# Set-up order: first block hand-over on the vector engine, and the order of row transposes and offset convolutions in the tensor engine's early blocks

A Trainium2 kernel in raw Bass, reviewed for correctness before it was run.

## The reference

~~~python
import numpy as np
import jax
import jax.numpy as jnp
def _softmax(x, axis=-1):
    return jax.nn.softmax(x, axis=axis)
def _gelu(x):
    return jax.nn.gelu(x, approximate=True)
def _silu(x):
    return jax.nn.silu(x)
def _sigmoid(x):
    return jax.nn.sigmoid(x)
def _layernorm(x, axis=-1, eps=1e-5):
    m = jnp.mean(x, axis=axis, keepdims=True)
    v = jnp.var(x, axis=axis, keepdims=True)
    return (x - m) / jnp.sqrt(v + eps)
def _scatter_add(tgt, idx, src, axis=0):
    return tgt.at[idx].add(src)
def _segment_sum(src, seg, n):
    return jax.ops.segment_sum(src, seg, n)
kernel_name = 'mk_conv_seq_d1_conv_nchw256_4ba7ab'
def setup_inputs(seed: int = 0):
    np.random.seed(seed)
    _w = jnp.asarray
    def _rec_inputs():
        import jax
        import jax.numpy as jnp
        _gk = jax.random.key(seed)
        x = 1.648e-05 + 1 * jax.random.normal(jax.random.fold_in(_gk, 1), (4, 256, 96, 96), jnp.float32)
        return x
    x = _rec_inputs()
    def _L0_conv_setup():
        import jax, jax.numpy as jnp
        import numpy as np
        N, CIN, COUT, H, W = (4, 256, 256, 96, 96)
        K = 9
        EPS = 1e-05
        def _conv3x3(x, w):
            return jax.lax.conv_general_dilated(x, w, window_strides=(1, 1), padding=((1, 1), (1, 1)), dimension_numbers=('NCHW', 'OIHW', 'NCHW'))
        def _bilinear_sample(img, sy, sx):
            y0 = jnp.floor(sy)
            x0 = jnp.floor(sx)
            wy1 = sy - y0
            wx1 = sx - x0
            wy0 = 1.0 - wy1
            wx0 = 1.0 - wx1
            def gather(yi, xi):
                valid = (yi >= 0) & (yi < H) & (xi >= 0) & (xi < W)
                yc = jnp.clip(yi, 0, H - 1).astype(jnp.int32)
                xc = jnp.clip(xi, 0, W - 1).astype(jnp.int32)
                v = img[:, yc, xc]
                return v * valid[None].astype(img.dtype)
            out = gather(y0, x0) * (wy0 * wx0)[None] + gather(y0, x0 + 1) * (wy0 * wx1)[None] + gather(y0 + 1, x0) * (wy1 * wx0)[None] + gather(y0 + 1, x0 + 1) * (wy1 * wx1)[None]
            return out
        key = jax.random.key(seed)
        ks = jax.random.split(key, 9)
        x = jax.random.normal(ks[0], (N, CIN, H, W), dtype=jnp.float32)
        w_off = jax.random.normal(ks[1], (27, CIN, 3, 3), dtype=jnp.float32) * 0.01
        b_off = jax.random.normal(ks[2], (27,), dtype=jnp.float32) * 0.1
        w = jax.random.normal(ks[3], (COUT, CIN, 3, 3), dtype=jnp.float32) * (1.0 / np.sqrt(CIN * 9))
        gamma = 1.0 + 0.1 * jax.random.normal(ks[4], (COUT,), dtype=jnp.float32)
        beta = 0.1 * jax.random.normal(ks[5], (COUT,), dtype=jnp.float32)
        mean = 0.1 * jax.random.normal(ks[6], (COUT,), dtype=jnp.float32)
        var = jax.random.uniform(ks[7], (COUT,), dtype=jnp.float32, minval=0.5, maxval=1.5)
        return {'x': x, 'w_off': w_off, 'b_off': b_off, 'w': w, 'gamma': gamma, 'beta': beta, 'mean': mean, 'var': var}
    _L0_conv_all = _L0_conv_setup()
    _L0_conv_in = {k: v for k, v in _L0_conv_all.items() if k in ('w_off', 'b_off', 'w', 'gamma', 'beta', 'mean', 'var', )}
    del _L0_conv_all
    return {
        "x": x,
        "L0_conv_w_off": _L0_conv_in["w_off"],
        "L0_conv_b_off": _L0_conv_in["b_off"],
        "L0_conv_w": _L0_conv_in["w"],
        "L0_conv_gamma": _L0_conv_in["gamma"],
        "L0_conv_beta": _L0_conv_in["beta"],
        "L0_conv_mean": _L0_conv_in["mean"],
        "L0_conv_var": _L0_conv_in["var"],
    }
def reference(x, L0_conv_w_off, L0_conv_b_off, L0_conv_w, L0_conv_gamma, L0_conv_beta, L0_conv_mean, L0_conv_var):
    import jax
    import jax.numpy as jnp
    def _L0_conv_ref(x, w_off, b_off, w, gamma, beta, mean, var):
        import jax, jax.numpy as jnp
        import numpy as np
        N, CIN, COUT, H, W = (4, 256, 256, 96, 96)
        K = 9
        EPS = 1e-05
        def _conv3x3(x, w):
            return jax.lax.conv_general_dilated(x, w, window_strides=(1, 1), padding=((1, 1), (1, 1)), dimension_numbers=('NCHW', 'OIHW', 'NCHW'))
        def _bilinear_sample(img, sy, sx):
            y0 = jnp.floor(sy)
            x0 = jnp.floor(sx)
            wy1 = sy - y0
            wx1 = sx - x0
            wy0 = 1.0 - wy1
            wx0 = 1.0 - wx1
            def gather(yi, xi):
                valid = (yi >= 0) & (yi < H) & (xi >= 0) & (xi < W)
                yc = jnp.clip(yi, 0, H - 1).astype(jnp.int32)
                xc = jnp.clip(xi, 0, W - 1).astype(jnp.int32)
                v = img[:, yc, xc]
                return v * valid[None].astype(img.dtype)
            out = gather(y0, x0) * (wy0 * wx0)[None] + gather(y0, x0 + 1) * (wy0 * wx1)[None] + gather(y0 + 1, x0) * (wy1 * wx0)[None] + gather(y0 + 1, x0 + 1) * (wy1 * wx1)[None]
            return out
        om = _conv3x3(x, w_off) + b_off[None, :, None, None]
        off_x = om[:, 0:K]
        off_y = om[:, K:2 * K]
        mask = jax.nn.sigmoid(om[:, 2 * K:3 * K])
        ky, kx = jnp.meshgrid(jnp.arange(-1, 2, dtype=jnp.float32), jnp.arange(-1, 2, dtype=jnp.float32), indexing='ij')
        ky = ky.reshape(K)
        kx = kx.reshape(K)
        gy = jnp.arange(H, dtype=jnp.float32)[None, :, None]
        gx = jnp.arange(W, dtype=jnp.float32)[None, None, :]
        sy = off_y + ky[None, :, None, None] + gy[None]
        sx = off_x + kx[None, :, None, None] + gx[None]
        val = jax.vmap(_bilinear_sample)(x, sy, sx)
        val = val * mask[:, None]
        out = jnp.einsum('nckhw,ock->nohw', val, w.reshape(COUT, CIN, K))
        inv = gamma * jax.lax.rsqrt(var + EPS)
        out = out * inv[None, :, None, None] + (beta - mean * inv)[None, :, None, None]
        return jax.nn.relu(out)
    def _gn(v, G=32, eps=1e-5):
        B_, C_, H_, W_ = v.shape
        g = v.reshape(B_, G, C_ // G, H_, W_)
        m = jnp.mean(g, axis=(2, 3, 4), keepdims=True)
        s = jnp.var(g, axis=(2, 3, 4), keepdims=True)
        return ((g - m) / jnp.sqrt(s + eps)).reshape(v.shape)
    def _ln_c(v, eps=1e-6):
        m = jnp.mean(v, axis=1, keepdims=True)
        s = jnp.var(v, axis=1, keepdims=True)
        return (v - m) / jnp.sqrt(s + eps)
    def _ln_t(v, eps=1e-5):
        m = jnp.mean(v, axis=-1, keepdims=True)
        s = jnp.var(v, axis=-1, keepdims=True)
        return (v - m) / jnp.sqrt(s + eps)
    def _to_tokens(v):
        B_, C_, H_, W_ = v.shape
        return v.reshape(B_, C_, H_ * W_).transpose(0, 2, 1)
    def _from_tokens(t, like):
        B_, C_, H_, W_ = like.shape
        return t.transpose(0, 2, 1).reshape(B_, C_, H_, W_)
    x = _L0_conv_ref(x, L0_conv_w_off, L0_conv_b_off, L0_conv_w, L0_conv_gamma, L0_conv_beta, L0_conv_mean, L0_conv_var)
    return x
_drawn_inputs = setup_inputs
def setup_inputs(seed=0):
    import zlib
    import numpy as np
    out = dict(_drawn_inputs(seed))
    spreads = {}
    factors = {}
    for name, (base, spread) in spreads.items():
        noise = np.random.default_rng([zlib.crc32(name.encode()), seed]).standard_normal(out[name].shape)
        drawn = base * np.exp(spread * noise) if base else spread * noise
        out[name] = jnp.asarray(drawn.astype(out[name].dtype))
    for name, factor in factors.items():
        out[name] = (out[name] * factor).astype(out[name].dtype)
    return out
~~~

## The kernel before

This version passed the check below.

~~~python
import numpy as np
import concourse.bass as bass
from concourse import mybir
from contextlib import ExitStack
N, C, O, H, W = 4, 256, 256, 96, 96
TAPS = 9
EPS = 1e-5
P = 128
HALVES = C // P
ROWS = 8
PIX = ROWS * W
VISITS = ROWS // 2
TILES = PIX // P
TRI = 3
GROUPS = TILES // TRI
GPIX = TRI * P
GROWS = GPIX // W
BPI = H // ROWS
BLOCKS = N * BPI
TRIPLES = GROUPS * TAPS
TW = W + 2
TH = H + 1
NOFF = 3 * TAPS
RING = 4
CORNERS = 4
CONV_AT = [(0, 1, 2), (8, 9, 10)]
TURN_AT = (1, 3, 5, 7)
SHIFT_AT = (4, 12)
SUM_AT = (5, 13)
CARRY_AT = 12
TAKE_AT = (7, 15)
COORDS_AT = 16
IDX = TILES * TAPS
WTS = IDX * CORNERS
DXP = 32
def shape_constants():
    ident = np.eye(P, dtype=np.float32)
    sel = np.zeros((3 * DXP, NOFF), np.float32)
    for dx in range(3):
        sel[dx * DXP + np.arange(NOFF), np.arange(NOFF)] = 1.0
    tap = np.arange(TAPS)
    kxy = np.broadcast_to(np.concatenate([tap % 3 - 1, tap // 3 - 1]), (P, 2 * TAPS)).astype(np.float32)
    lane, blk, tile = np.meshgrid(np.arange(P), np.arange(BLOCKS), np.arange(TILES), indexing="ij")
    pix = tile * P + lane
    gxy = np.stack([pix % W, (blk % BPI) * ROWS + pix // W], -1).astype(np.float32)
    return {"ident": ident, "sel": sel, "kxy": np.ascontiguousarray(kxy),
            "gxy": np.ascontiguousarray(gxy.reshape(P, BLOCKS * TILES * 2))}
def build(nc, x, w_off, b_off, w, gamma, beta, mean, var, ident_in, sel_in, kxy_in, gxy_in, out):
    f32, i32, u32 = mybir.dt.float32, mybir.dt.int32, mybir.dt.uint32
    ALU = mybir.AluOpType
    ACT = mybir.ActivationFunctionType
    ds = bass.ds
    tables = [nc.dram_tensor(f"corner_table{n}", (TH * TW, 2 * C), f32, kind="Internal").ap() for n in range(N)]
    ctx = ExitStack()
    with ctx:
        def sb(name, shape, dt=f32):
            return ctx.enter_context(nc.sbuf_tensor(name, shape, dt))
        def pb(name, shape):
            return ctx.enter_context(nc.psum_tensor(name, shape, f32))
        def sem(name):
            return ctx.enter_context(nc.semaphore(name))
        ident = sb("ident", [P, P])
        sel = sb("sel", [3 * DXP, NOFF])
        kxy = sb("kxy", [P, 2 * TAPS])
        gxy = sb("gxy", [P, BLOCKS * TILES * 2])
        zeros = sb("zeros", [P, 2 * C])
        w_cko = sb("w_cko", [P, HALVES * TAPS, O])
        woff_c = sb("woff_c", [P, HALVES * 3, 3 * DXP])
        boff = sb("boff", [P, NOFF])
        bn = sb("bn", [P, 4, HALVES])
        bn_t = sb("bn_t", [P, 4, HALVES])
        bn_scale = sb("bn_scale", [P, HALVES])
        bn_bias = sb("bn_bias", [P, HALVES])
        xbuf = [sb(f"xbuf{i}", [P, HALVES, (ROWS + 2) * W]) for i in range(2)]
        trow = [sb(f"trow{i}", [W, ROWS, C]) for i in range(2)]
        zc = [sb(f"zc{i}", [3 * DXP, GROWS, W]) for i in range(2)]
        om = sb("om", [P, TILES, NOFF])
        mask = sb("mask", [P, TILES, TAPS])
        pos = sb("pos", [P, TILES, 2, TAPS])
        pos_i = sb("pos_i", [P, TILES, 2, TAPS], i32)
        base = sb("base", [P, TILES, 2, TAPS])
        above = sb("above", [P, TILES, 2, TAPS])
        frac1 = sb("frac1", [P, TILES, 2, TAPS])
        frac0 = sb("frac0", [P, TILES, 2, TAPS])
        my = sb("my", [P, 2, TILES, TAPS])
        idx_all = sb("idx_all", [P, BLOCKS * IDX], u32)
        wts_all = sb("wts_all", [P, BLOCKS * WTS])
        idx_cur = [sb(f"idx_cur{i}", [P, IDX], u32) for i in range(2)]
        wts_cur = [sb(f"wts_cur{i}", [P, WTS]) for i in range(2)]
        corners = sb("corners", [P, RING, TRI, CORNERS * C])
        val = [sb(f"val{i}", [P, TRI, C]) for i in range(2)]
        val_c = [sb(f"val_c{i}", [P, HALVES, GPIX]) for i in range(2)]
        out_sb = [sb(f"out_sb{i}", [P, HALVES, GPIX]) for i in range(2)]
        acc = [pb(f"acc{i}", [P, 512]) for i in range(HALVES)]
        vt = [pb(f"vt{i}", [P, HALVES, 512]) for i in range(2)]
        zo = pb("zo", [P, 512])
        xt = pb("xt", [P, 2, C])
        zo_early = [zo, acc[0]]
        xt_early = [xt[:, :, :], acc[1][:, :].rearrange("p (r c) -> p r c", r=2)]
        w_bank = [vt[k // 2][:, k % 2, :] for k in range(4)]
        flat_ring = corners[:, :, :, :].rearrange("p r t c -> p (r t c)")
        w_raw = flat_ring[:, 0:HALVES * C * TAPS].rearrange("p (h c k) -> p h c k", h=HALVES, k=TAPS)
        woff_raw = flat_ring[0:NOFF, HALVES * C * TAPS:(HALVES + 1) * C * TAPS].rearrange("p (c k) -> p c k", k=TAPS)
        loaded_conv = sem("loaded_conv")
        loaded_small = sem("loaded_small")
        loaded_w = sem("loaded_w")
        filled = sem("filled")
        padded = sem("padded")
        woff_done = sem("woff_done")
        w_turned = sem("w_turned")
        woff_copied = sem("woff_copied")
        w_copied = sem("w_copied")
        bn_root = sem("bn_root")
        setup_step = sem("setup_step")
        setup_done = sem("setup_done")
        x_loaded = [sem(f"x_loaded{i}") for i in range(2)]
        carried = sem("carried")
        xt_ready = sem("xt_ready")
        xt_free = sem("xt_free")
        rows_free = sem("rows_free")
        table_written = sem("table_written")
        z_ready = sem("z_ready")
        z_free = sem("z_free")
        zc_ready = sem("zc_ready")
        om_ready = sem("om_ready")
        om_full = sem("om_full")
        mask_ready = sem("mask_ready")
        math_step = sem("math_step")
        cur_ready = sem("cur_ready")
        gathered = [[sem(f"gathered{i}_{j}") for j in range(TRI)] for i in range(RING)]
        turns = sem("turns")
        product = sem("product")
        mixed = sem("mixed")
        transposed = sem("transposed")
        evicted = sem("evicted")
        multiplied = sem("multiplied")
        acc_free = sem("acc_free")
        out_free = sem("out_free")
        stored = [sem(f"stored{i}") for i in range(GROUPS)]
        MIX = 3 * TRI
        W_BANKS = HALVES * TAPS // 2
        block = ctx.enter_context(nc.Block())
        x_v = x.rearrange("n (h c) r w -> n c h (r w)", c=P)
        out_v = out.rearrange("n (h o) r w -> n o h (r w)", o=P)
        table_v = [t.rearrange("(y x) (d c) -> x y d c", x=TW, d=2) for t in tables]
        @block.sync
        def _(sp):
            def load_rows(img, i):
                buf, done = xbuf[i % 2], x_loaded[i % 2]
                src = x_v[ds(img, 1)].rearrange("n c h r -> (n c) h r")
                first = (i * ROWS - 1) * W
                zero_row = zeros[:, 0:HALVES * W].rearrange("p (h w) -> p h w", h=HALVES)
                if i == 0:
                    sp.dma_start(buf[:, :, 0:W], zero_row).then_inc(done, 16)
                    sp.dma_start(buf[:, :, W:], src[:, :, 0:(ROWS + 1) * W]).then_inc(done, 16)
                elif i == BPI - 1:
                    sp.dma_start(buf[:, :, 2 * W:(ROWS + 1) * W], src[:, :, first + 2 * W:]).then_inc(done, 16)
                    sp.dma_start(buf[:, :, (ROWS + 1) * W:], zero_row).then_inc(done, 16)
                else:
                    for h in range(HALVES):
                        sp.dma_start(buf[:, h, 2 * W:],
                                     src[:, h, first + 2 * W:first + (ROWS + 2) * W]).then_inc(done, 16)
            def write_table(img, a, i):
                t = table_v[img]
                sp.wait_ge(xt_free, 2 + VISITS * (a + 1))
                if a > 0:
                    sp.wait_ge(table_written, 32 * a)
                sp.sem_inc(rows_free, 1)
                y = i * ROWS + 1
                sp.dma_start(t[1:1 + W, y:y + ROWS, 0, :], trow[i % 2][:, :, :]).then_inc(table_written, 16)
                sp.dma_start(t[1:1 + W, y - 1:y - 1 + ROWS, 1, :], trow[i % 2][:, :, :]).then_inc(table_written, 16)
            def load_ahead(img, a, i):
                img = img + (i + 2) // BPI
                if img < N:
                    sp.wait_ge(xt_ready, VISITS * (a + 1))
                    sp.wait_ge(z_ready, 2 * (a + 1))
                    if (i + 2) % BPI == 0:
                        sp.wait_ge(carried, a + 3)
                    load_rows(img, (i + 2) % BPI)
            def store(img, b, i, h):
                g = GROUPS * b + h
                sp.wait_ge(acc_free, g + 2)
                if g > 0:
                    sp.wait_ge(stored[1 - h], 16 * ((g + 1) // 2))
                sp.sem_inc(out_free, 1)
                dst = out_v[ds(img, 1)].rearrange("n o h r -> (n o) h r")
                r0 = i * PIX + h * GPIX
                sp.dma_start(dst[:, :, r0:r0 + GPIX], out_sb[h][:, :, :]).then_inc(stored[h], 16)
            sp.sem_inc(rows_free, 1)
            sp.sem_inc(out_free, 1)
            sp.dma_start(woff_raw, w_off.rearrange("o c a b -> o c (a b)")).then_inc(loaded_conv, 16)
            sp.dma_start(ident[:, :], ident_in).then_inc(loaded_conv, 16)
            sp.wait_ge(filled, 1)
            load_rows(0, 0)
            load_rows(0, 1)
            sp.dma_start(sel[:, :], sel_in).then_inc(loaded_small, 16)
            sp.dma_start(boff[:, :], b_off.rearrange("(a n) -> a n", a=1).broadcast_to([P, NOFF])).then_inc(loaded_small, 16)
            sp.dma_start(kxy[:, :], kxy_in).then_inc(loaded_small, 16)
            sp.dma_start(gxy[:, :], gxy_in).then_inc(loaded_small, 16)
            for j, v in enumerate((gamma, beta, mean, var)):
                sp.dma_start(bn[:, j, :], v.rearrange("(h p) -> p h", p=P),
                             allow_slow_non_contiguous=True).then_inc(loaded_small, 16)
            for h in range(HALVES):
                sp.dma_start(w_raw[:, h], w[h * P:(h + 1) * P].rearrange("o c a b -> o c (a b)")).then_inc(loaded_w, 16)
            for n in range(N):
                t = table_v[n]
                sp.dma_start(t[1:1 + W, 0, 0, :], zeros[0:W, 0:C]).then_inc(padded, 16)
                sp.dma_start(t[1:1 + W, TH - 1, 1, :], zeros[0:W, 0:C]).then_inc(padded, 16)
                for col in (0, TW - 1):
                    sp.dma_start(t[col, :, :, :].rearrange("y d c -> y (d c)"), zeros[0:TH, :]).then_inc(padded, 16)
            for i in range(BPI):
                write_table(0, i, i)
                load_ahead(0, i, i)
            for m in range(N):
                for i in range(BPI):
                    b = m * BPI + i
                    if m + 1 < N:
                        write_table(m + 1, b + BPI, i)
                    store(m, b, i, 0)
                    if m + 1 < N:
                        load_ahead(m + 1, b + BPI, i)
                    store(m, b, i, 1)
            for h in range(GROUPS):
                sp.wait_ge(stored[h], 16 * BLOCKS)
            sp.wait_ge(table_written, 32 * BLOCKS)
            sp.wait_ge(padded, 16 * 4 * N)
        @block.gpsimd
        def _(pool):
            nc.gpsimd.memset(zeros[:, :], 0.0).then_inc(filled, 1)
            nc.gpsimd.memset(woff_c[:, :, :], 0.0).then_inc(filled, 1)
            for v in zc:
                nc.gpsimd.memset(v[:, :, :], 0.0).then_inc(filled, 1)
            pool.wait_ge(padded, 16 * 4 * N)
            pool.wait_ge(w_turned, W_BANKS)
            for m in range(N):
                pool.wait_ge(table_written, 32 * BPI * (m + 1))
                with pool.Fori(0, BPI // 2) as pair:
                    for par in range(2):
                        b = pair * 2 + (m * BPI + par)
                        pool.wait_ge(cur_ready, b + 1)
                        for s in range(TRIPLES):
                            slot, tap, h = (TRIPLES * par + s) % RING, s % TAPS, s // TAPS
                            for j in range(TRI):
                                col = (TRI * h + j) * TAPS + tap
                                pool.wait_ge(mixed, b * (TRIPLES * MIX) + (MIX * s + 7 + j))
                                pool.sem_inc(turns, 1)
                                nc.gpsimd.indirect_dma_start(
                                    out=corners[:, slot, j, :], out_offset=None,
                                    in_=tables[m],
                                    in_offset=bass.IndirectOffsetOnAxis(ap=idx_cur[par][:, col:col + 1], axis=0),
                                ).then_inc(gathered[slot][j], 16)
        @block.scalar
        def _(act):
            def copy_rows(a, par, v, banks):
                if v == 0:
                    act.wait_ge(rows_free, a + 1)
                act.wait_ge(xt_ready, a * VISITS + (v + 1))
                nc.scalar.copy(trow[par][:, 2 * v:2 * v + 2, :], banks[v % len(banks)][0:W, :, :]).then_inc(xt_free, 1)
            def carry_rows(a, par):
                act.wait_ge(x_loaded[1 - par], (a + par) * 16 + 32)
                act.wait_ge(xt_ready, a * VISITS + VISITS)
                act.wait_ge(z_ready, a * 2 + 2)
                nc.scalar.copy(xbuf[par][:, :, 0:2 * W], xbuf[1 - par][:, :, PIX:PIX + 2 * W]).then_inc(carried, 1)
            def sigmoid(a):
                act.wait_ge(om_full, a + 1)
                nc.scalar.activation(mask[:, :, :], om[:, :, 2 * TAPS:3 * TAPS], ACT.Sigmoid).then_inc(mask_ready, 1)
            def first_product(b, par, s):
                slot, tap, h = (TRIPLES * par + s) % RING, s % TAPS, s // TAPS
                t1 = b * TRIPLES + s + 1
                use = (TRIPLES * par + s) // RING + 1
                if s == 0:
                    act.wait_ge(cur_ready, b + 1)
                act.wait_ge(transposed, t1)
                for j in range(TRI):
                    act.wait_ge(gathered[slot][j], (b - par) * (16 * TRIPLES // RING) + 16 * use)
                    col = ((TRI * h + j) * TAPS + tap) * CORNERS
                    nc.scalar.activation(val[s % 2][:, j, :], corners[:, slot, j, 0:C], ACT.Copy,
                                         scale=wts_cur[par][:, col:col + 1]).then_inc(product, 1)
            def evict(b, s):
                t1 = b * TRIPLES + s + 1
                act.wait_ge(transposed, t1 + 2)
                act.wait_ge(multiplied, t1)
                nc.scalar.copy(val_c[s % 2][:, :, :], vt[s % 2][:, :, 0:GPIX]).then_inc(evicted, 1)
            def finish_group(b, h):
                act.wait_ge(multiplied, b * TRIPLES + (TAPS * (h + 1) + 2))
                act.wait_ge(out_free, b * GROUPS + (h + 1))
                nc.scalar.activation(out_sb[h][:, 0, :], acc[0][:, 0:GPIX], ACT.Relu,
                                     bias=bn_bias[:, 0:1], scale=bn_scale[:, 0:1])
                nc.scalar.activation(out_sb[h][:, 1, :], acc[1][:, 0:GPIX], ACT.Relu,
                                     bias=bn_bias[:, 1:2], scale=bn_scale[:, 1:2]).then_inc(acc_free, 1)
            def step_b(b, par, s, with_a, last=False, last_a=False):
                if s + 1 < TRIPLES:
                    first_product(b, par, s + 1)
                elif not last:
                    first_product(b + 1, 1 - par, 0)
                if s == TAPS:
                    finish_group(b, 0)
                evict(b, s)
                if with_a and s - 1 in TURN_AT:
                    copy_rows(b + BPI, par, TURN_AT.index(s - 1), [xt])
                if with_a and s == CARRY_AT and not (last_a and par == 1):
                    carry_rows(b + BPI, par)
                if with_a and s == COORDS_AT:
                    sigmoid(b + BPI)
            def stage_b(b, par, with_a, last, last_a=False):
                for s in range(1, TRIPLES):
                    step_b(b, par, s, with_a, last, last_a)
                if not last:
                    first_product(b + 1, 1 - par, 1)
                    finish_group(b, 1)
                    evict(b + 1, 0)
                else:
                    finish_group(b, 1)
            act.sem_inc(xt_free, 2)
            act.sem_inc(w_copied, 4)
            act.sem_inc(evicted, 2)
            act.sem_inc(acc_free, 1)
            act.sem_inc(carried, 1)
            def early(pair):
                for par in range(2):
                    a = pair * 2 + par
                    for v in range(VISITS):
                        copy_rows(a, par, v, xt_early)
                    carry_rows(a, par)
                    sigmoid(a)
            act.wait_ge(x_loaded[0], 32)
            nc.scalar.copy(xbuf[1][:, :, 0:2 * W], xbuf[0][:, :, PIX:PIX + 2 * W]).then_inc(carried, 1)
            early(0)
            for k in range(W_BANKS):
                act.wait_ge(w_turned, k + 1)
                nc.scalar.copy(w_cko[:, 2 * k:2 * k + 2, :].rearrange("p g o -> p (g o)"),
                               w_bank[k % 4]).then_inc(w_copied, 1)
            act.wait_ge(setup_step, 1)
            nc.scalar.activation(bn_t[:, 1, :], bn_t[:, 0, :], ACT.Sqrt).then_inc(bn_root, 1)
            with act.Fori(1, BPI // 2) as pair:
                early(pair)
            act.wait_ge(setup_done, 1)
            first_product(0, 0, 0)
            step_b(0, 0, 0, False)
            with act.Fori(0, (BLOCKS - BPI) // 2 - 1) as pair:
                for par in range(2):
                    stage_b(pair * 2 + par, par, True, False)
            for par in range(2):
                stage_b(BLOCKS - BPI - 2 + par, par, True, False, last_a=True)
            with act.Fori((BLOCKS - BPI) // 2, BLOCKS // 2 - 1) as pair:
                for par in range(2):
                    stage_b(pair * 2 + par, par, False, False)
            stage_b(BLOCKS - 2, 0, False, False)
            stage_b(BLOCKS - 1, 1, False, True)
        @block.vector
        def _(dve):
            def shift_partials(a, part, bank):
                dve.wait_ge(z_ready, a * 2 + (part + 1))
                z = bank[0:3 * DXP, 0:GPIX].rearrange("p (r w) -> p r w", w=W)
                nc.vector.tensor_copy(zc[part][0:DXP, :, 1:W], z[0:DXP, :, 0:W - 1])
                nc.vector.tensor_copy(zc[part][DXP:2 * DXP, :, :], z[DXP:2 * DXP, :, :])
                nc.vector.tensor_copy(zc[part][2 * DXP:3 * DXP, :, 0:W - 1],
                                      z[2 * DXP:3 * DXP, :, 1:W]).then_inc(zc_ready, 1)
            def take_offsets(a, part, bank):
                dve.wait_ge(om_ready, a * 2 + (part + 1))
                op = nc.vector.tensor_tensor(
                    om[:, TRI * part:TRI * (part + 1), :],
                    bank[:, GPIX:GPIX + TRI * NOFF].rearrange("p (t n) -> p t n", n=NOFF),
                    boff[:, :].unsqueeze(1).broadcast_to([P, TRI, NOFF]), ALU.add)
                op.then_inc(z_free, 1)
            MATH = 18
            def coordinates(a):
                done = [0]
                def step(ins):
                    done[0] += 1
                    ins.then_inc(math_step, 1)
                    dve.wait_ge(math_step, a * MATH + done[0])
                om_xy = om[:, :, 0:2 * TAPS]
                pos_f = pos[:, :, :, :].rearrange("p t d k -> p t (d k)")
                flat = [v[:, :, :, :].rearrange("p t d k -> p (t d k)") for v in (pos, pos_i, base, above, frac1, frac0)]
                pos1, posi1, base1, above1, frac11, frac01 = flat
                grid = gxy[:, ds(a * (TILES * 2), TILES * 2)].rearrange("p (t d) -> p t d", d=2)
                dve.wait_ge(z_free, a * 2 + 4)
                dve.sem_inc(om_full, 1)
                step(nc.vector.tensor_tensor(pos_f, om_xy, kxy[:, :].unsqueeze(1).broadcast_to([P, TILES, 2 * TAPS]), ALU.add))
                step(nc.vector.tensor_tensor(pos[:, :, :, :], pos[:, :, :, :],
                                             grid.unsqueeze(3).broadcast_to([P, TILES, 2, TAPS]), ALU.add))
                step(nc.vector.tensor_scalar(pos1, pos1, -1.0, float(H), ALU.max, ALU.min))
                step(nc.vector.tensor_copy(posi1, pos1))
                step(nc.vector.tensor_copy(base1, posi1))
                step(nc.vector.tensor_tensor(above1, base1, pos1, ALU.is_gt))
                step(nc.vector.tensor_tensor(base1, base1, above1, ALU.subtract))
                step(nc.vector.tensor_scalar(base1, base1, float(H - 1), None, ALU.min))
                step(nc.vector.tensor_tensor(frac11, pos1, base1, ALU.subtract))
                step(nc.vector.tensor_scalar(frac01, frac11, -1.0, 1.0, ALU.mult, ALU.add))
                bx, by = base[:, :, 0, :], base[:, :, 1, :]
                step(nc.vector.tensor_scalar(above[:, :, 0, :], by, float(TW), float(TW + 1), ALU.mult, ALU.add))
                idx = idx_all[:, ds(a * IDX, IDX)].rearrange("p (t k) -> p t k", k=TAPS)
                step(nc.vector.tensor_tensor(idx, above[:, :, 0, :], bx, ALU.add))
                dve.wait_ge(mask_ready, a + 1)
                step(nc.vector.tensor_tensor(my[:, 0], frac0[:, :, 1, :], mask[:, :, :], ALU.mult))
                step(nc.vector.tensor_tensor(my[:, 1], frac1[:, :, 1, :], mask[:, :, :], ALU.mult))
                wq = wts_all[:, ds(a * WTS, WTS)].rearrange("p (t k q) -> p t k q", k=TAPS, q=CORNERS)
                for q in range(CORNERS):
                    fx = (frac0, frac1)[q // 2][:, :, 0, :]
                    step(nc.vector.tensor_tensor(wq[:, :, :, q], my[:, q % 2], fx, ALU.mult))
                assert done[0] == MATH
            def take_block(b, par):
                nc.vector.tensor_copy(idx_cur[par][:, :], idx_all[:, ds(b * IDX, IDX)])
                nc.vector.tensor_copy(wts_cur[par][:, :], wts_all[:, ds(b * WTS, WTS)]).then_inc(cur_ready, 1)
            def mix(b, par, s):
                slot, tap, h = (TRIPLES * par + s) % RING, s % TAPS, s // TAPS
                for q in range(1, CORNERS):
                    for j in range(TRI):
                        if q == 1:
                            dve.wait_ge(product, b * (TRIPLES * TRI) + (TRI * s + j + 1))
                        else:
                            dve.wait_ge(mixed, b * (TRIPLES * MIX) + ((RING + s) * MIX + TRI * (q - 2) + j + 1))
                        col = ((TRI * h + j) * TAPS + tap) * CORNERS + q
                        nc.vector.scalar_tensor_tensor(
                            val[s % 2][:, j, :], corners[:, slot, j, q * C:(q + 1) * C], wts_cur[par][:, col:col + 1],
                            val[s % 2][:, j, :], ALU.mult, ALU.add).then_inc(mixed, 1)
            def stage_b(b, par, with_a, last):
                for s in range(TRIPLES):
                    mix(b, par, s)
                    if with_a and s in SHIFT_AT:
                        shift_partials(b + BPI, SHIFT_AT.index(s), zo)
                    if with_a and s in TAKE_AT:
                        take_offsets(b + BPI, TAKE_AT.index(s), zo)
                    if with_a and s == COORDS_AT:
                        coordinates(b + BPI)
                    if s == 13 and not last:
                        take_block(b + 1, 1 - par)
            dve.sem_inc(z_free, 2)
            dve.sem_inc(mixed, RING * MIX)
            dve.wait_ge(filled, 4)
            dve.wait_ge(woff_done, 1)
            nc.vector.tensor_copy(
                woff_c[:, :, :].rearrange("p g (x n) -> p g x n", x=3)[:, :, :, 0:NOFF],
                vt[0][:, 0, 0:HALVES * TAPS * NOFF].rearrange("p (g x n) -> p g x n", x=3, n=NOFF)).then_inc(woff_copied, 1)
            dve.wait_ge(loaded_small, 16 * 8)
            def early(pair):
                for par in range(2):
                    a = pair * 2 + par
                    for part in range(2):
                        shift_partials(a, part, zo_early[part])
                    for part in range(2):
                        take_offsets(a, part, zo_early[part])
                    coordinates(a)
            early(0)
            steps = [0]
            def step(ins):
                steps[0] += 1
                ins.then_inc(setup_step, 1)
                dve.wait_ge(setup_step, steps[0])
            step(nc.vector.tensor_scalar(bn_t[:, 0, :], bn[:, 3, :], EPS, None, ALU.add))
            dve.wait_ge(bn_root, 1)
            v_e, root, y, t2 = (bn_t[:, j, :] for j in range(4))
            step(nc.vector.reciprocal(y, root))
            step(nc.vector.tensor_tensor(t2, y, y, ALU.mult))
            step(nc.vector.tensor_tensor(t2, t2, v_e, ALU.mult))
            step(nc.vector.tensor_scalar(t2, t2, -0.5, 1.5, ALU.mult, ALU.add))
            step(nc.vector.tensor_tensor(y, y, t2, ALU.mult))
            step(nc.vector.tensor_tensor(bn_scale[:, :], bn[:, 0, :], y, ALU.mult))
            step(nc.vector.tensor_tensor(t2, bn[:, 2, :], bn_scale[:, :], ALU.mult))
            nc.vector.tensor_tensor(bn_bias[:, :], bn[:, 1, :], t2, ALU.subtract).then_inc(setup_done, 1)
            with dve.Fori(1, BPI // 2) as pair:
                early(pair)
            take_block(0, 0)
            with dve.Fori(0, (BLOCKS - BPI) // 2) as pair:
                for par in range(2):
                    stage_b(pair * 2 + par, par, True, False)
            with dve.Fori((BLOCKS - BPI) // 2, BLOCKS // 2 - 1) as pair:
                for par in range(2):
                    stage_b(pair * 2 + par, par, False, False)
            stage_b(BLOCKS - 2, 0, False, False)
            stage_b(BLOCKS - 1, 1, False, True)
        @block.tensor
        def _(pe):
            def convolve(a, par, part, banks, third=None):
                if part == 0 and third in (None, 0):
                    pe.wait_ge(x_loaded[par], (a - par) * 16 + 32)
                    pe.wait_ge(carried, a + 1)
                if third in (None, 0):
                    pe.wait_ge(z_free, a * 2 + (part + 3 - len(banks)))
                for g in range(HALVES * 3) if third is None else (2 * third, 2 * third + 1):
                    half, ky = g // 3, g % 3
                    r = part * GROWS + ky
                    mm = nc.tensor.matmul(banks[part % len(banks)][0:3 * DXP, 0:GPIX], woff_c[:, g, :],
                                          xbuf[par][:, half, r * W:(r + GROWS) * W],
                                          start=(g == 0), stop=(g == HALVES * 3 - 1))
                if third in (None, 2):
                    mm.then_inc(z_ready, 1)
            def turn_rows(a, par, visits, banks):
                for v in visits:
                    pe.wait_ge(xt_free, a * VISITS + (v + 3 - len(banks)))
                    for j in range(2):
                        for half in range(HALVES):
                            r = 2 * v + j + 1
                            mm = nc.tensor.transpose(banks[v % len(banks)][0:W, j, half * P:(half + 1) * P],
                                                     xbuf[par][:, half, r * W:(r + 1) * W], ident[:, :])
                    mm.then_inc(xt_ready, 1)
            def sum_taps(a, part, bank):
                pe.wait_ge(zc_ready, a * 2 + (part + 1))
                zc_f = zc[part][:, :, :].rearrange("p r w -> p (r w)")
                for j in range(TRI):
                    mm = nc.tensor.matmul(bank[:, GPIX + j * NOFF:GPIX + (j + 1) * NOFF],
                                          zc_f[:, j * P:(j + 1) * P], sel[:, :], start=True, stop=True)
                mm.then_inc(om_ready, 1)
            def transpose_values(b, s):
                t1 = b * TRIPLES + s + 1
                pe.wait_ge(evicted, t1)
                for j in range(TRI):
                    pe.wait_ge(mixed, b * (TRIPLES * MIX) + ((RING + s) * MIX + 7 + j))
                    for half in range(HALVES):
                        mm = nc.tensor.transpose(vt[s % 2][:, half, j * P:(j + 1) * P],
                                                 val[s % 2][:, j, half * P:(half + 1) * P], ident[:, :])
                mm.then_inc(transposed, 1)
            def multiply(b, s):
                tap, h = s % TAPS, s // TAPS
                pe.wait_ge(evicted, b * TRIPLES + s + 3)
                if tap == 0:
                    pe.wait_ge(acc_free, b * GROUPS + (h + 1))
                for oh in range(HALVES):
                    for half in range(HALVES):
                        mm = nc.tensor.matmul(acc[oh][:, 0:GPIX],
                                              w_cko[:, half * TAPS + tap, oh * P:(oh + 1) * P],
                                              val_c[s % 2][:, half, :],
                                              start=(tap == 0 and half == 0),
                                              stop=(tap == TAPS - 1 and half == HALVES - 1))
                mm.then_inc(multiplied, 1)
            def stage_b(b, par, with_a, last):
                for s in range(TRIPLES):
                    group_end = s % TAPS == TAPS - 1
                    if group_end:
                        multiply(b, s)
                    if s + 1 < TRIPLES:
                        transpose_values(b, s + 1)
                    elif not last:
                        transpose_values(b + 1, 0)
                    if not group_end:
                        multiply(b, s)
                    for part in range(2):
                        if with_a and s in CONV_AT[part]:
                            convolve(b + BPI, par, part, [zo], CONV_AT[part].index(s))
                    if with_a and s in TURN_AT:
                        turn_rows(b + BPI, par, [TURN_AT.index(s)], [xt])
                    if with_a and s in SUM_AT:
                        sum_taps(b + BPI, SUM_AT.index(s), zo)
            pe.sem_inc(transposed, 2)
            pe.sem_inc(multiplied, 2)
            pe.wait_ge(loaded_conv, 16 * 2)
            for half in range(HALVES):
                for k in range(TAPS):
                    col = (half * TAPS + k) * NOFF
                    mm = nc.tensor.transpose(vt[0][:, 0, col:col + NOFF],
                                             woff_raw[:, half * P:(half + 1) * P, k], ident[0:NOFF, 0:NOFF])
            mm.then_inc(woff_done, 1)
            pe.wait_ge(woff_copied, 1)
            pe.wait_ge(loaded_small, 16 * 8)
            def early(pair):
                for par in range(2):
                    a = pair * 2 + par
                    convolve(a, par, 0, zo_early)
                    convolve(a, par, 1, zo_early)
                    for part in range(2):
                        turn_rows(a, par, (2 * part, 2 * part + 1), xt_early)
                        sum_taps(a, part, zo_early[part])
            early(0)
            pe.wait_ge(loaded_w, 16 * HALVES)
            for k in range(W_BANKS):
                pe.wait_ge(w_copied, k + 1)
                for j in range(2):
                    half, tap = (2 * k + j) // TAPS, (2 * k + j) % TAPS
                    for oh in range(HALVES):
                        col = j * O + oh * P
                        mm = nc.tensor.transpose(w_bank[k % 4][:, col:col + P],
                                                 w_raw[:, oh, half * P:(half + 1) * P, tap], ident[:, :])
                mm.then_inc(w_turned, 1)
            with pe.Fori(1, BPI // 2) as pair:
                early(pair)
            pe.wait_ge(w_copied, 4 + W_BANKS)
            pe.wait_ge(xt_free, 2 + VISITS * BPI)
            pe.wait_ge(z_free, 2 + 2 * BPI)
            transpose_values(0, 0)
            with pe.Fori(0, (BLOCKS - BPI) // 2) as pair:
                for par in range(2):
                    stage_b(pair * 2 + par, par, True, False)
            with pe.Fori((BLOCKS - BPI) // 2, BLOCKS // 2 - 1) as pair:
                for par in range(2):
                    stage_b(pair * 2 + par, par, False, False)
            stage_b(BLOCKS - 2, 0, False, False)
            stage_b(BLOCKS - 1, 1, False, True)
_INS = ["x", "L0_conv_w_off", "L0_conv_b_off", "L0_conv_w", "L0_conv_gamma", "L0_conv_beta",
        "L0_conv_mean", "L0_conv_var"]
def kernel(**inputs):
    import numpy as _np
    import concourse.bacc as _bacc
    from concourse import mybir as _mybir
    from concourse.bass_utils import run_bass_kernel_spmd as _run
    nc = _bacc.Bacc("TRN2", target_bir_lowering=False, num_devices=1)
    arrays, args = {}, []
    given = {name: _np.ascontiguousarray(inputs[name]) for name in _INS}
    for name, a in {**given, **shape_constants()}.items():
        arrays[f"in_{name}"] = a
        args.append(nc.dram_tensor(f"in_{name}", a.shape, _mybir.dt.from_np(a.dtype), kind="ExternalInput").ap())
    out = nc.dram_tensor("out", (N, O, H, W), _mybir.dt.float32, kind="ExternalOutput").ap()
    build(nc, *args, out)
    r = _run(nc, [arrays], core_ids=[0])
    return r.results[0]["out"]
~~~

## The change

The change shortens the path to the first gathers. The vector engine publishes the indices and weights of block 0 before it works through blocks 2 to 11. On the tensor engine the last block of image 0 transposes its rows before its offset convolutions. The corner table of image 0 is then complete sooner, and gathering can begin while the last offsets are still being computed.

~~~diff
--- before.py
+++ after.py
@@ -458,11 +458,11 @@
             step(nc.vector.tensor_tensor(y, y, t2, ALU.mult))
             step(nc.vector.tensor_tensor(bn_scale[:, :], bn[:, 0, :], y, ALU.mult))
             step(nc.vector.tensor_tensor(t2, bn[:, 2, :], bn_scale[:, :], ALU.mult))
             nc.vector.tensor_tensor(bn_bias[:, :], bn[:, 1, :], t2, ALU.subtract).then_inc(setup_done, 1)
+            take_block(0, 0)
             with dve.Fori(1, BPI // 2) as pair:
                 early(pair)
-            take_block(0, 0)
             with dve.Fori(0, (BLOCKS - BPI) // 2) as pair:
                 for par in range(2):
                     stage_b(pair * 2 + par, par, True, False)
             with dve.Fori((BLOCKS - BPI) // 2, BLOCKS // 2 - 1) as pair:
@@ -552,17 +552,19 @@
                                              woff_raw[:, half * P:(half + 1) * P, k], ident[0:NOFF, 0:NOFF])
             mm.then_inc(woff_done, 1)
             pe.wait_ge(woff_copied, 1)
             pe.wait_ge(loaded_small, 16 * 8)
-            def early(pair):
-                for par in range(2):
-                    a = pair * 2 + par
-                    convolve(a, par, 0, zo_early)
-                    convolve(a, par, 1, zo_early)
-                    for part in range(2):
+            def early(a, par, rows_first=False):
+                if rows_first:
+                    turn_rows(a, par, range(VISITS), xt_early)
+                convolve(a, par, 0, zo_early)
+                convolve(a, par, 1, zo_early)
+                for part in range(2):
+                    if not rows_first:
                         turn_rows(a, par, (2 * part, 2 * part + 1), xt_early)
-                        sum_taps(a, part, zo_early[part])
-            early(0)
+                    sum_taps(a, part, zo_early[part])
+            for a in range(2):
+                early(a, a)
             pe.wait_ge(loaded_w, 16 * HALVES)
             for k in range(W_BANKS):
                 pe.wait_ge(w_copied, k + 1)
                 for j in range(2):
@@ -571,10 +573,13 @@
                         col = j * O + oh * P
                         mm = nc.tensor.transpose(w_bank[k % 4][:, col:col + P],
                                                  w_raw[:, oh, half * P:(half + 1) * P, tap], ident[:, :])
                 mm.then_inc(w_turned, 1)
-            with pe.Fori(1, BPI // 2) as pair:
-                early(pair)
+            with pe.Fori(1, BPI // 2 - 1) as pair:
+                for par in range(2):
+                    early(pair * 2 + par, par)
+            early(BPI - 2, 0)
+            early(BPI - 1, 1, rows_first=True)
             pe.wait_ge(w_copied, 4 + W_BANKS)
             pe.wait_ge(xt_free, 2 + VISITS * BPI)
             pe.wait_ge(z_free, 2 + 2 * BPI)
             transpose_values(0, 0)
~~~

## The check

The check is the build for the chip, then a run in the instruction-level simulator with its race detector on. The run must end, and the outputs must be finite and agree with the reference within bounds. The ways it can end:

A. it passes
B. a data race: two accesses to the same memory (SBUF, PSUM or DRAM) that nothing orders, a PSUM bank conflict among them
C. a semaphore race: a wait that different increments can meet, or an increment or clear that is not ordered with a wait and can change what the wait sees
D. deadlock or hang: instructions wait on each other for ever, whether the build finds the cycle, the simulator stops, or the run times out
E. NaN or inf turns up in an output or on the way
F. wrong values: finite, but they differ from the reference by more than the check allows
G. a read of memory that was never written or still holds another tile's data, or an access out of bounds
H. the build refuses the kernel: no space, an operand or instruction that the hardware rules do not allow, or a check of the builder such as low-precision accumulation
I. the chip stops the program with an error

## The review, before the run

**Trips and counts.** `pe.Fori(1, BPI // 2 - 1)` covers pairs 1 to 4, which are blocks 2 to 9. Blocks 0 and 1 run before it and blocks 10 and 11 after it, so all twelve are covered once. `xt_ready`, `z_ready` and `om_ready` receive the same totals as before.

**`take_block(0, 0)` moved up.** It reads the block 0 slices of `idx_all` and `wts_all`. `early(0)` finished them, and every step of `coordinates` is waited on through `math_step`. `cur_ready` still reaches 1 once. The gathers also wait for `padded`, `w_turned` at 9 and `table_written` at 384, so the weights staged in `corners` have been read and table 0 is complete. The first four ring uses fit the initial `mixed` of 36. Safe.

**PSUM banks.** For block 11, `turn_rows` uses `xt` and `acc[1]`, and each visit waits on `xt_free`. `convolve` uses `zo` and `acc[0]` and waits for `z_free` at 23 and 24. The final waits of 50 on `xt_free` and 26 on `z_free` still stand before `transpose_values(0, 0)`. Safe.

**Deadlock.** Block 11's visits 2 and 3 wait for `xt_free` at 47 and 48, so ACT must have passed `carry_rows(10)`, `sigmoid(10)` and `copy_rows(11, 0)`. These need `z_ready` 22, `om_full` 11, `x_loaded[1]` 192 and `rows_free` 12. All of them come from block 10's work or from SP steps already reachable. No cycle.

**Refill of `xbuf`.** `load_ahead(0, 11, 11)` waits for both `xt_ready` 48 and `z_ready` 24, so the swapped order does not let SP overwrite `xbuf[1]` early. Safe.

**Fill of `xbuf[1]` for block 11: the least trusted place.** The only PE waits for loaded rows are in `convolve`, at part 0: `pe.wait_ge(x_loaded[par], (a - par) * 16 + 32)` and `pe.wait_ge(carried, a + 1)`. `turn_rows` waits on `xt_free` alone and had relied on running after `convolve`. With `rows_first=True`, it reads `xbuf[1]` before PE has waited for `x_loaded[1]` at 192.

Does another chain supply the order?
- Visit 0 waits for `xt_free` at 44 + 1 = 45. Two of those are initial, so 43 copies suffice, up to `copy_rows(10, …, v=2)`.
- Visit 1 waits for 46, up to `v=3` of block 10.
- ACT waits for `x_loaded[1]` at 192 only in `carry_rows(10, 0)`, which stands after `v=3`. Only visits 2 and 3, at 47 and 48, lie behind it.
- `rows_free` at 11 shows only that SP reached `write_table(0, 9, 9)`. `load_ahead(0, 9, 9)`, which starts this load, comes after that.
- SP, DVE and Pool never wait on `x_loaded`. PE's earlier waits cover block 9 (160 on `x_loaded[1]`) and block 10 (192 on `x_loaded[0]`).

Visits 0 and 1 transpose rows 1 to 4 of `xbuf[1]`. Row 1 comes from `carry_rows(9)`, which precedes block 10's copies on ACT, so it is ordered. Rows 2 to 4 are written by `sp.dma_start(buf[:, :, 2 * W:(ROWS + 1) * W], …)`, and nothing orders that DMA before the reads.

Queue order does not help either. As the Trainium skill's page "DMA: Bandwidth & Descriptors" states, only the full completion count of a DMA shows that its data has landed.

PE spends block 10's convolutions and transposes in between, so the load will often have landed and the values may come out right. The accesses are still unordered, and a detector that follows semaphore order should report the DMA write against the PE read. If the load were late, block 9's rows would enter the table as finite wrong values.

**Numerics, shapes, build.** Operands, dtypes and access patterns are unchanged. `xbuf[1]` holds older rows, so no unwritten bytes are read.

Chances: A 7%, B 87%, C 2%, D 1%, E 0.5%, F 1%, G 1%, H 0.3%, I 0.2%.

Forecast: B

## The result

The version failed with a data race.

~~~text
RaceCondition: Single-core race (core 0)
READ(xbuf1) without proper synchronization with prior op WRITE(xbuf1) that updates x_loaded1 to 176, but this READ only waited on x_loaded1 >= 160. The prior op is SDMA packets on HWDGE queue of SP (qSPDynamicHW) engines 0,1,2,3,4,5,6,7,8,9,10,11,12,13,14,15 (#70 on engine 0).
Prior Instruction I-174 :  SP DMACopy wait:S[z_ready]>=20 out=[dt.float32@xbuf1_set+192:[[1920, 128], [960, 2], [1, 672]]] in=[dt.float32@in_x_set+8544:[[9216, 128], [1179648, 2], [1, 672]]] queue=qSPDynamicHW mode=Copy oob_is_err=True cce_op=AluOpType.bypass single_packet=False ant_dge_precooked=True  update:S[x_loaded1]+=16
Current Instruction I-10409 :  PE Matmult out=[dt.float32@xt_set+256:[[512, 96], [1, 128]]] in=[dt.float32@ident_set:[[128, 128], [1, 128]], dt.float32@xbuf1_set+192:[[1920, 128], [1, 96]]] start_tensor_calc=True stop_tensor_calc=True is_transpose=True tile_size=(128, 128) tile_position=(0, 0) 
~~~

## The repair

A later version passed the same check. Against the failing version:

~~~diff
--- before.py
+++ after.py
@@ -472,10 +472,12 @@
             stage_b(BLOCKS - 1, 1, False, True)
         @block.tensor
         def _(pe):
+            def await_rows(a, par):
+                pe.wait_ge(x_loaded[par], (a - par) * 16 + 32)
+                pe.wait_ge(carried, a + 1)
             def convolve(a, par, part, banks, third=None):
                 if part == 0 and third in (None, 0):
-                    pe.wait_ge(x_loaded[par], (a - par) * 16 + 32)
-                    pe.wait_ge(carried, a + 1)
+                    await_rows(a, par)
                 if third in (None, 0):
                     pe.wait_ge(z_free, a * 2 + (part + 3 - len(banks)))
                 for g in range(HALVES * 3) if third is None else (2 * third, 2 * third + 1):
@@ -555,6 +557,7 @@
             pe.wait_ge(loaded_small, 16 * 8)
             def early(a, par, rows_first=False):
                 if rows_first:
+                    await_rows(a, par)
                     turn_rows(a, par, range(VISITS), xt_early)
                 convolve(a, par, 0, zo_early)
                 convolve(a, par, 1, zo_early)
~~~

## Which parts matter

Each of these was run through the same check:

- only the part of the repair at lines 475 to 478 (from `def convolve(a, par, part, banks, third=None):`) of the failing version: failed with a data race, as before

## Why

**The fault.** `turn_rows` has no wait of its own for loaded rows. It waits only with `pe.wait_ge(xt_free, a * VISITS + (v + 3 - len(banks)))`, which protects the PSUM bank it writes. On PE, the waits for the rows stood inside `convolve`, at part 0: `pe.wait_ge(x_loaded[par], (a - par) * 16 + 32)` and `pe.wait_ge(carried, a + 1)`. While `convolve` ran first in every early block, `turn_rows` was covered by them. `early(BPI - 1, 1, rows_first=True)` reverses that order for block 11, so PE reads `xbuf[1]` before it meets those waits.

**The message, item by item.**
- The source offset of the write is 8544 = 89 · 96. In `load_rows`, `first + 2 * W` equals 8544 for i = 11. The length 672 is seven rows of 96, and the destination offset 192 is row 2. This is the first DMA of the `i == BPI - 1` branch. Its wait `S[z_ready]>=20` is `2 * (a + 1)` with a = 9, so `load_ahead(0, 9, 9)` issued it.
- Blocks 1, 3, 5, 7 and 9 each add 32 to `x_loaded[1]`, which makes 160. The two DMAs for block 11 raise it to 176 and then 192.
- The read is a PE transpose from `xbuf1` offset 192, row 2, into `xt` offset 256, which is j = 1, half = 0. With r = 2 · v + j + 1 = 2, that is visit v = 0.
- "only waited on x_loaded1 >= 160" matches the wait of `convolve(9, 1, 0, …)`: (9 − 1) · 16 + 32.

**No other chain orders the two.** Visit 0 waits for `xt_free` at 45. Two of those are initial, so 43 copies suffice, ending with visit 2 of block 10 in `copy_rows`. ACT waits for `x_loaded[1]` at 192 only in `carry_rows(10, 0)`, after all the row copies of block 10. Visit 1, at 46, is open in the same way, while visits 2 and 3, at 47 and 48, lie behind that carry. The run stopped at visit 0, so it does not show visit 1 itself.

Row 1, which visit 0 reads first, was not reported. `carry_rows(9, 1)` writes it, and that stands on ACT before the block 10 copies that visit 0 waits for.

**The repair.** The line that removes the fault is `await_rows(a, par)` in `early`, before `turn_rows`. For block 11 it waits for `x_loaded[1]` at 192 and `carried` at 12. The value 192 is the full count of both DMAs, so this is a true order and does not merely silence the detector.

Moving the two waits into a helper changes nothing by itself: that part alone failed with a data race as before. The call without the helper would name an undefined function and was not run. Writing the two waits directly under `if rows_first:` would be equivalent (not run).

By the trace above, `x_loaded` is the wait that closes the reported race, because row 1 was already ordered. A repair without the `carried` wait was not run. `convolve` repeats both waits later without effect.

**Not involved.** The earlier `take_block(0, 0)` and the split of the early loop stay in the version that passed.

**Not settled.** The output does not show whether the load had landed when PE read the rows, nor whether any value came out wrong.

## On a chip

It could do harm on a chip: if the load were late, PE would transpose block 9's rows from `xbuf[1]` in visits 0 and 1, and they would be copied on into the corner table of image 0, giving finite wrong values and no error. This rests on the code and on the Trainium skill's page "DMA: Bandwidth & Descriptors", by which only the full semaphore count shows that the data has landed. Nothing shown says how often the load would be late.

## The review in hindsight

The review forecast the right letter and the right place. The deciding step was to ask where PE learns that rows are loaded: "The only PE waits for loaded rows are in `convolve`, at part 0", while "`turn_rows` waits on `xt_free` alone and had relied on running after `convolve`".

It then tested whether another engine supplies the order, with numbers: `xt_free` at 45 reaches only visit 2 of block 10, whereas ACT waits for 192 in `carry_rows(10, 0)`, later in its program. This separated visits 0 and 1 from visits 2 and 3.

It also separated row 1, written by the carry, from rows 2 to 4, written by the DMA. The tool's offsets decode to row 2 in visit 0, and it reports a last wait of 160, which agrees with the review's "PE's earlier waits cover block 9 (160 on `x_loaded[1]`)". Its clearance of the moved `take_block(0, 0)` is consistent with the repaired version, which keeps that move and passed. No real flaw stands out.

## What to carry to other kernels

When two calls on one engine are swapped, list the waits inside the call that used to come first, and check which of them the other call relied on. A wait that guards the output bank does not by itself show that the input has arrived. Before calling the order safe by way of another engine, count which instruction of that engine the semaphore value really reaches. For a DMA, require the full count of every transfer that writes the bytes.
